# A change to a kernel

A Trainium2 kernel in raw Bass. Each change is traced through the code before it is run; then its result is given, and at the end why.

## The inputs

From the reference program:

~~~python
kernel_name = 'mk_vit_tower_d1_tok_img768_r4_859951'
~~~

The reference program's inputs, by name, type and shape:

~~~text
x: float32 [16, 3, 112, 112]
L0_tok_conv_w: float32 [192, 3, 16, 16]
L0_tok_conv_b: float32 [192]
L0_tok_pos_table: float32 [1024, 192]
L0_attn_W_Q: float32 [12, 192, 64]
L0_attn_b_Q: float32 [12, 64]
L0_attn_W_K: float32 [12, 192, 64]
L0_attn_b_K: float32 [12, 64]
L0_attn_W_V: float32 [12, 192, 64]
L0_attn_b_V: float32 [12, 64]
L0_attn_W_O: float32 [12, 64, 192]
L0_attn_b_O: float32 [192]
L0_ffn_gate_w: float32 [8, 192]
L0_ffn_w13: float32 [8, 1024, 192]
L0_ffn_w2: float32 [8, 192, 512]
L0_ffn_norm_w: float32 [8, 192]
~~~

## The kernel

This version passes the check below. Parts that the changes do not touch are left out, as marked.

~~~python
from contextlib import ExitStack
import numpy as np
import concourse.bass as bass
from concourse import mybir
IMAGES, CHANNELS, SIDE, PATCH = 16, 3, 112, 16
PER_SIDE = SIDE // PATCH
TOK = PER_SIDE * PER_SIDE
D = 192
DA, DR = 128, 64
HEADS, DH = 12, 64
QKV = HEADS * DH
HP = HEADS // 2
EXPERTS, TOPK, HID = 8, 2, 512
N = IMAGES * TOK
CAP = -(-5 * TOPK * N // (4 * EXPERTS))
GRID = 32
PT = 2 * TOK
PAIRS = IMAGES // 2
PH = 4
SLOT = 64
EVEN = TOK + 1
KC = CHANNELS * PATCH * PATCH // 128
STRIDE = 256
EROWS = (CAP + 1) // 2
EC = 2 * EROWS
JT = HID // 128
XW = D + 4
LAID = 112
ONCHIP = ((EXPERTS - 2, 1), (EXPERTS - 1, 0), (EXPERTS - 1, 1))
PARTS = 2
QUARTERS = 4
FAR = float(1 << 20)
# ... lines 33 to 39 stand in the diff
    parts = nc.dram_tensor("parts", [TOPK * N + EXPERTS * STRIDE, D], f32, kind="Internal").ap()
    with ExitStack() as ctx:
        def sb(name, shape, dt=f32):
            return ctx.enter_context(nc.sbuf_tensor(name, shape, dt))
        def sem(name):
            return ctx.enter_context(nc.semaphore(name))
# ... lines 46 to 63 stand in the diff
        filler = sb("filler", [128, 512], bf16)
        xp = sb("xp", [128, PH, KC, PT])
        h = sb("h", [PT, PAIRS, D])
# ... lines 67 to 69 left out
        qT = sb("qT", [128, HP, PH, 2, SLOT])
        kT = sb("kT", [128, HP, PH, 2, TOK])
        v = sb("v", [128, PH, QKV])
        stats = sb("stats", [PT, 2, 6])
        mv = sb("mv", [PT, 2, 2])
        ve = sb("ve", [PT, 2])
# ... lines 76 to 86 stand in the diff
        stats2 = sb("stats2", [PT, 2, 6])
        mv2 = sb("mv2", [PT, 2, 2])
        ve2 = sb("ve2", [PT, 2, 2])
        scale2 = sb("scale2", [PT, PH, 2])
        shift2 = sb("shift2", [PT, PH, 2])
        bscale = sb("bscale", [PT, PH, 2])
        row = sb("row", [PT, 2, TOPK, XW])
        top = sb("top", [PT, 2, 8])
        topi = sb("topi", [PT, 2, 8], u32)
        oneh = sb("oneh", [PT, 2, TOPK, EXPERTS])
        both = sb("both", [PT, 2, EXPERTS], bf16)
        seen = sb("seen", [PT, EXPERTS], bf16)
        gap = sb("gap", [PT, 2])
        ratio = sb("ratio", [PT, 2])
        picked = sb("picked", [PT, TOPK, EXPERTS])
        place = sb("place", [PT, TOPK])
        far = sb("far", [PT, TOPK])
        first = sb("first", [PT, 2, TOPK])
        slotf = sb("slotf", [PT, TOPK])
        slot = sb("slot", [PT, PH, TOPK], u32)
        wsum = sb("wsum", [PT, 1])
        share = sb("share", [PT, 2, TOPK])
        csum = sb("csum", [PT, 1])
        base = sb("base", [PT, PAIRS, D])
# ... lines 111 to 117 stand in the diff
        zeA = sb("zeA", [128, 2, 2, EC], f32r)
        zeR = sb("zeR", [128, 2, EC], f32r)
        tokens_row = sb("tokens_row", [EROWS, N])
# ... lines 121 to 126 left out
        hT = vflat[:, 0:2 * JT * EC].rearrange("p (j t n) -> p j t n", j=2, t=JT)
        sg = vflat[:, 2 * JT * EC:2 * JT * EC + 4 * EC].rearrange("p (k n) -> p k n", k=4)
        qflat = qT[:].rearrange("p a b c d -> p (a b c d)")
# ... lines 130 to 136 stand in the diff
        ld_w = [sem(f"ld_w{j}") for j in range(2)]
        ld_d = [sem(f"ld_d{j}") for j in range(2)]
        ld_e = [sem(f"ld_e{j}") for j in range(2)]
        y_zeroed, all_zeroed, filler_ready = (sem(x) for x in ("y_zeroed", "all_zeroed", "filler_ready"))
        conv_done, yt_done, v_done, qk_done = (sem(x) for x in ("conv_done", "yt_done", "v_done", "qk_done"))
        s_done, pt_done, z_done, wo_done = (sem(x) for x in ("s_done", "pt_done", "z_done", "wo_done"))
        h2t_done, lg_done, before_done = (sem(x) for x in ("h2t_done", "lg_done", "before_done"))
# ... lines 144 to 151 stand in the diff
        both_ready, gap_ready, ratio_ready = (sem(x) for x in ("both_ready", "gap_ready", "ratio_ready"))
        before_read, slot_ready, seen_ready, base_ready = (sem(x) for x in ("before_read", "slot_ready", "seen_ready", "base_ready"))
        scattered = [[sem(f"scattered{a}{k}") for k in range(TOPK)] for a in range(2)]
        dve_seq, pool_seq = sem("dve_seq"), sem("pool_seq")
        et_done, gu_done, down_done = sem("et_done"), sem("gu_done"), sem("down_done")
        zehi_ready, zelo_ready, sg_ready, hT_ready = (sem(x) for x in ("zehi_ready", "zelo_ready", "sg_ready", "hT_ready"))
        ehi_ready, elo_ready, toke_ready, ye_ready = (sem(x) for x in ("ehi_ready", "elo_ready", "toke_ready", "ye_ready"))
        sent = [[sem(f"sent{j}{r}") for r in range(2)] for j in range(2)]
        ld_numbers = sem("ld_numbers")
        ld_part = [[sem(f"ld_part{k}{b}") for b in range(PARTS)] for k in range(TOPK)]
        member_ready, yohi_ready, yolo_ready, combined = (sem(x) for x in ("member_ready", "yohi_ready", "yolo_ready", "combined"))
        out_ready, stored = sem("out_ready"), sem("stored")
        CA = KC // 2
        FIRST, LAST = range(PH), range(PH, PAIRS)
        block = ctx.enter_context(nc.Block())
        def conv_bank(p):
# ... lines 168 to 174 stand in the diff
            return (s + PH + 2,) if -2 <= s < 2 else ()
        def quarter(t, b):
            n = PAIRS // QUARTERS
            return t[b * n * PT:(b + 1) * n * PT, :].rearrange("(p q) d -> q p d", q=PT)
        def quarter_of(t, b):
            n = PAIRS // QUARTERS
# ... lines 181 to 190 left out
        def _(sp):
# ... lines 192 to 195 left out
            def load_slots(e, j):
                sp.dma_start(xe[:, j], slots[bass.ds(e * STRIDE, STRIDE), :].rearrange("(p two) d -> p two d", two=2)).then_inc(ld_e[j], 16)
            sp.dma_start(convw[:, 0:CA], conv_w[:, 0:CA]).then_inc(ld_conv[0], 16)
            sp.dma_start(xp[:, 0], patches[0]).then_inc(ld_x[0], 16)
            sp.dma_start(convw[:, CA:KC], conv_w[:, CA:KC]).then_inc(ld_conv[1], 16)
            for p in FIRST[1:]:
                sp.dma_start(xp[:, p], patches[p]).then_inc(ld_x[p], 16)
            for w in range(3):
                sp.dma_start(raw[:, w * 2 * QKV:(w + 1) * 2 * QKV], w_qkv[w]).then_inc(ld_qkv[w], 16)
# ... lines 205 to 218 stand in the diff
            for j in range(2):
                load_w2(j, j)
            sp.dma_start(tokens_row[:], numbers).then_inc(ld_numbers, 16)
            for a in range(2):
                for k in range(TOPK):
                    sp.wait_ge(scattered[a][k], 16 * PAIRS // 2)
# ... lines 225 to 247 left out
        def _(pe):
            mm = nc.tensor.matmul
            def conv(p):
# ... lines 251 to 255 left out
                for c in range(KC):
                    if p == 0 and c % CA == 0:
                        pe.wait_ge(ld_conv[c // CA], 16)
                    last = mm(ps[0:PT, conv_bank(p), 0:D], xp[:, p % PH, c, :], convw[:, c, :], start=(c == 0), stop=(c == KC - 1))
# ... lines 260 to 272 left out
            def values(p):
# ... lines 274 to 278 left out
                for j in range(2):
# ... lines 280 to 285 left out
                    last = mm(o, yR[:, q, :], wqkv[:, 2, 1, 1, c], start=False, stop=True)
                last.then_inc(v_done, 1)
            def queries_keys(half):
                pe.wait_ge(ylo_ready, PH * (half + 1))
                for n in range(2 * HP):
                    w, hp = n // HP, n % HP
# ... lines 292 to 304 left out
                    mm(o, wqkv[:, w, 0, 0, c], tokens(yA[:, 0]), start=True, stop=False)
                    mm(o, wqkv[:, w, 0, 0, c], tokens(yA[:, 1]), start=False, stop=False)
                    mm(o, wqkv[:, w, 1, 0, c], tokens(yA[:, 0]), start=False, stop=False)
                    mm(o, wqkv[:, w, 0, 1, c], tokens(yR[:]), start=False, stop=False)
                    mm(o, wqkv[:, w, 1, 1, c], tokens(yR[:]), start=False, stop=True).then_inc(qk_done, 1)
            def scores(p):
                if p >= 1:
                    pe.wait_ge(sm_ready, p)
                for hp in range(HP):
                    if p % PH == 0:
# ... lines 315 to 325 stand in the diff
                pe.wait_ge(v_ready, p + 1)
                for hp in range(HP):
                    last = nc.tensor.transpose(ps[:, 2 + hp // 3, (hp % 3) * 128:(hp % 3 + 1) * 128],
                                               prob[:, p % 2, 2 * hp:2 * hp + 2].rearrange("p a t -> p (a t)"), ident[:])
                last.then_inc(pt_done, 1)
            def outputs(p):
                pe.wait_ge(pt_ready, p + 1)
                if p >= 1:
                    pe.wait_ge(z_ready, p)
                for hp in range(HP):
                    for i in range(2):
                        r = slice(SLOT * i, SLOT * (i + 1))
                        for a in range(2):
                            hd = 2 * hp + a
                            last = mm(ps[DH * a:DH * (a + 1), 4 + i, hp * TOK:(hp + 1) * TOK], v[r, p % PH, DH * hd:DH * (hd + 1)], probT[r, hp, a, :],
                                      start=True, stop=True)
                last.then_inc(z_done, 1)
            def project(p):
                pe.wait_ge(z_ready, p + 1)
# ... lines 345 to 356 stand in the diff
                for c in range(2):
                    last = nc.tensor.transpose(ps[0:D // 2, 6, 256 + c * PT:256 + (c + 1) * PT], h2[:, p % PH, c * D // 2:(c + 1) * D // 2], ident[0:PT, 0:PT])
                last.then_inc(h2t_done, 1)
            def logits(p):
                pe.wait_ge(h2T_ready, p + 1)
                if p >= 1:
                    pe.wait_ge(before_read, p)
                else:
                    pe.wait_ge(ylo_ready, PH + 2)
                for c in range(2):
                    last = mm(ps[0:PT, 7, 256:256 + EXPERTS], h2T[:, c, :], gatec[:, c, :], start=(c == 0), stop=(c == 1))
# ... lines 368 to 374 left out
            def bias_values():
# ... lines 376 to 380 left out
                for c in range(2):
                    last = mm(ps[0:D // 2, 7, 256:256 + EXPERTS], mean[:], gatew[:, c, :], start=(c == 0), stop=(c == 1))
                last.then_inc(bo_done, 1)
            def keep_busy(n, bank):
                for _ in range(n):
                    mm(ps[:, bank, :], filler[:, 0:128], filler[:], start=True, stop=True)
            pe.wait_ge(filler_ready, 1)
            keep_busy(8, 0)
            for p in FIRST:
                conv(p)
                if p == PH - 2:
                    pe.wait_ge(ld_columns, 16)
# ... lines 393 to 395 left out
            keep_busy(8, conv_bank(0))
            transpose_y(PH - 1)
            keep_busy(6, conv_bank(0))
# ... lines 399 to 404 stand in the diff
                if in_pairs(s + 2) and s != PH - 2:
                    scores(s + 2)
                if s in (0, 1, 2):
# ... lines 408 to 410 left out
                if in_pairs(s - 1):
                    project(s - 1)
                if in_pairs(s - 2):
# ... lines 414 to 418 left out
                if s == PH - 2:
                    transpose_y(PAIRS - 1)
                if in_pairs(s):
                    outputs(s)
                if in_pairs(s - 1):
                    transpose_h2(s - 1)
                if in_pairs(s - 2):
                    count_before(s - 2)
# ... lines 427 to 433 stand in the diff
            def transpose_x(e, j):
                for r in range(2):
                    c = r * EROWS
                    nc.tensor.transpose(ps[:, j, c:c + EROWS], xe[0:EROWS, j, r, 0:DA], ident[0:EROWS, 0:EROWS])
                    last = nc.tensor.transpose(ps[0:DR, j, EC + c:EC + c + EROWS], xe[0:EROWS, j, r, DA:D], ident[0:EROWS, 0:EROWS])
                last.then_inc(et_done, 1)
            def gate_up(e):
# ... lines 441 to 443 left out
                for jt in range(JT):
                    if e >= 1:
                        pe.wait_ge(hT_ready, JT * (e - 1) + jt + 1)
                    for u in range(2):
# ... lines 448 to 455 left out
                        last = mm(o, wsp[:, j, 1, 1, w], zeR[:, j, :], start=False, stop=True)
                    last.then_inc(gu_done, 1)
            def down(e):
# ... lines 459 to 461 left out
                for r in range(2):
# ... lines 463 to 466 left out
                    for jt in range(JT):
                        last = mm(ps[0:EROWS, 6 + r, 0:D], hT[:, j, jt, r * EROWS:(r + 1) * EROWS], w2s[:, j, jt, :],
# ... lines 469 to 474 left out
            def combine(i):
# ... lines 476 to 480 left out
                for p in range(PAIRS):
                    o = ps[0:PT, p // 2, (p % 2) * D:(p % 2 + 1) * D]
                    mm(o, member[:, i, p * PT:(p + 1) * PT], yo[:, i, 0, :], start=(i == 0 and p % 2 == 0), stop=False)
                    last = mm(o, member[:, i, p * PT:(p + 1) * PT], yo[:, i, 1, :], start=False, stop=(i == len(ONCHIP) - 1 and p % 2 == 1))
# ... lines 485 to 499 left out
        @block.scalar
        def _(act):
            A = nc.scalar.activation
# ... lines 503 to 508 stand in the diff
                A(yA[:, 0, q, :].rearrange("q (i s) -> q i s", i=2)[:, :, 0:TOK], ps[:, bank, 0:PT].rearrange("q (i t) -> q i t", i=2), ACT.Copy)
                A(yR[0:DR, q, :].rearrange("q (i s) -> q i s", i=2)[:, :, 0:TOK], ps[0:DR, bank, 128:128 + PT].rearrange("q (i t) -> q i t", i=2),
                  ACT.Copy).then_inc(yhi_ready, 1)
            def queries_keys(half, some):
                for n in some:
                    w, hp = n // HP, n % HP
                    act.wait_ge(qk_done, 2 * HP * half + n + 1)
# ... lines 516 to 522 left out
            def diagonal(p):
# ... lines 524 to 526 left out
                A(probT[:].rearrange("k (b h) a t -> k b (h a) t", b=2), ps[:, 2:4, 0:384].rearrange("k b (h q) -> k b h q", q=SLOT)[:, :, :, 0:TOK],
                  ACT.Copy).then_inc(pt_ready, 1)
            def weigh_second(p):
                act.wait_ge(gap_ready, p + 1)
                if p >= 2:
                    act.wait_ge(bscale_ready, p - 1)
# ... lines 533 to 542 stand in the diff
            def outputs(p):
# ... lines 544 to 550 stand in the diff
                    act.wait_ge(ld_rowwise, 16)
                if p >= 2:
                    for k in range(TOPK):
                        act.wait_ge(scattered[p % 2][k], 16 * (p // 2))
                A(row[:, p % 2, :, 0:D], h2[:, p % PH, None, :].to_broadcast([PT, TOPK, D]), ACT.Identity, scale=scale2[:, p % PH, 1:2],
                  bias=shift2[:, p % PH, 1:2])
                A(row[:, p % 2, :, D + 1:D + 3], tno[:, p], ACT.Copy).then_inc(row_ready, 1)
# ... lines 558 to 562 left out
            def bases_of(p):
                act.wait_ge(bscale_ready, p + 1)
                A(base[:, p, :], h2[:, p % PH, :], ACT.Identity, scale=bscale[:, p % PH, 0:1], bias=bscale[:, p % PH, 1:2]).then_inc(base_ready, 1)
            def split_hi(e, c):
                j = e % 2
                if c == 0:
                    act.wait_ge(ld_w[j], 16 * (e // 2 + 1))
                A(wsp[:, j, 0, c, :], raw13[j][:, c * W13:(c + 1) * W13], ACT.Copy).then_inc(ehi_ready, 1)
# ... lines 571 to 578 left out
            act.wait_ge(ld_columns, 16)
            act.wait_ge(all_zeroed, 1)
            queries_keys(0, range(HP))
            A(bvx[:], bv[:, :, None].to_broadcast([128, HP, PT]), ACT.Copy).then_inc(bvx_ready, 1)
            for s in STEPS:
                if in_pairs(s):
# ... lines 585 to 612 stand in the diff
            def x_hi(e):
                j = e % 2
                act.wait_ge(et_done, e + 1)
                A(zeA[:, j, 0, :], ps[:, j, 0:EC], ACT.Copy, scale=raw13[j][:, 2 * W13:2 * W13 + 1])
                A(zeR[0:DR, j, :], ps[0:DR, j, EC:2 * EC], ACT.Copy, scale=raw13[j][0:DR, 2 * W13 + 1:2 * W13 + 2]).then_inc(zehi_ready, 1)
            def silu(e, jt):
# ... lines 619 to 621 left out
                A(sg[:, jt, :], ps[:, 2 + jt, 0:EC], ACT.Silu).then_inc(sg_ready, 1)
            def weigh(e):
                j = e % 2
                act.wait_ge(toke_ready, e + 1)
                for r in range(2):
                    act.wait_ge(down_done, 2 * e + r + 1)
                    if (e, r) in ONCHIP:
                        A(yo[:, ONCHIP.index((e, r)), 0, :], ps[0:EROWS, 6 + r, 0:D], ACT.Copy, scale=cwe[:, e, r:r + 1]).then_inc(yohi_ready, 1)
                        continue
# ... lines 631 to 637 stand in the diff
                silu(0, jt)
            for e in range(EXPERTS - 2):
                for jt in range(JT):
                    silu(e + 1, jt)
                    if jt < 2:
                        split_hi(e + 2, jt)
# ... lines 644 to 653 left out
        def _(pool):
            P = nc.gpsimd
# ... lines 656 to 677 left out
            def scales2(p):
# ... lines 679 to 681 left out
                P.tensor_scalar(ve2[:, a, 0:1], mv2[:, a, 1:2], 1.0, LN_EPS, ALU.mult, ALU.add).then_inc(pool_seq, 1)
                P.tensor_scalar(ve2[:, a, 1:2], mv2[:, a, 1:2], RMS_GAIN, RMS_BIAS, ALU.mult, ALU.add).then_inc(pool_seq, 1)
                P.tensor_scalar(shift2[:, q, 0:1], mv2[:, a, 0:1], -1.0, 0.0, ALU.mult, ALU.add).then_inc(pool_seq, 1)
                pool.wait_ge(pool_seq, n + 3)
                P.tensor_tensor(scale2[:, q, :], ve2[:, a, :], mhalf[:], ALU.pow).then_inc(pool_seq, 1)
                n += 4
                pool.wait_ge(pool_seq, n)
                P.tensor_tensor(shift2[:, q, 1:2], shift2[:, q, 0:1], scale2[:, q, 1:2], ALU.mult).then_inc(scale2_ready, 1)
            def biased(p):
# ... lines 691 to 699 stand in the diff
                if p == 0:
                    pool.wait_ge(zeroed, 16 * (EXPERTS + 1))
                for k in range(TOPK):
                    P.indirect_dma_start(slots, bass.IndirectOffsetOnAxis(slot[:, p % PH, k:k + 1], 0), row[:, p % 2, k, :], None,
                                         bounds_check=EXPERTS * STRIDE - 1, oob_is_err=False).then_inc(scattered[p % 2][k], 16)
            for p in FIRST:
                norm(p)
            for s in STEPS:
                for p in embedded(s - 1):
# ... lines 709 to 724 stand in the diff
                        continue
                    pool.wait_ge(toke_ready, e + 1)
                    pool.wait_ge(ye_ready, 2 * e + r + 1)
                    P.indirect_dma_start(parts, bass.IndirectOffsetOnAxis(toke[:, e, r:r + 1], 0), ye[0:EROWS, e % 2, r, :], None,
                                         bounds_check=TOPK * N + EXPERTS * STRIDE - 1, oob_is_err=True).then_inc(sent[e % 2][r], 16)
        @block.vector
        def _(dve):
            V = nc.vector
            n = 0
            def mark(ins):
                nonlocal n
                n += 1
                ins.then_inc(dve_seq, 1)
                return n
            def then(ins):
                dve.wait_ge(dve_seq, mark(ins))
# ... lines 741 to 751 left out
            def y_lo(p):
# ... lines 753 to 756 left out
                V.tensor_tensor(two(yA[:, 1, q, :])[:, :, 0:TOK], two(ps[:, bank, 0:PT]), two(yA[:, 0, q, :].bitcast(f32))[:, :, 0:TOK], ALU.subtract)
                V.tensor_tensor(two(yR[DR:128, q, :])[:, :, 0:TOK], two(ps[0:DR, bank, 128:128 + PT]), two(yR[0:DR, q, :].bitcast(f32))[:, :, 0:TOK],
                                ALU.subtract).then_inc(ylo_ready, 1)
            def keys(half, some):
                for hp in some:
                    m = HP + hp
                    dve.wait_ge(qk_done, 2 * HP * half + m + 1)
                    o = ps[:, (0, 1, 4, 5)[m % 4], 0:2 * PH * EVEN].rearrange("q (s t) -> q s t", t=EVEN)
# ... lines 765 to 789 stand in the diff
                if in_pairs(p):
                    dve.wait_ge(wo_done, p + 1)
# ... lines 792 to 794 left out
                    V.tensor_tensor(h2[:, p % PH, :], ps[0:PT, 6, 0:D], h[:, p, :], ALU.add).then_inc(h2_ready, 1)
                if in_pairs(r):
                    dve.wait_ge(lg_done, r + 1)
                    largest = mark(V.max(top[:, a, :], lg))
                if in_pairs(p):
                    dve.wait_ge(h2_ready, p + 1)
                    if p >= 2:
                        dve.wait_ge(scale2_ready, p - 1)
                    moments = mark(V.bn_stats(stats2[:, p % 2, :], h2[:, p % PH, :]))
                if in_pairs(r):
# ... lines 805 to 811 stand in the diff
                    V.bn_aggr(mv2[:, p % 2, :], stats2[:, p % 2, :]).then_inc(mv2_ready, 1)
                if in_pairs(r):
                    dve.wait_ge(index_ready, r + 1)
                    if r >= 2:
                        dve.wait_ge(seen_ready, r - 1)
                    onehot = mark(V.tensor_tensor(oneh[:, a], eno[:], topi[:, a, 0:TOPK, None].to_broadcast([PT, TOPK, EXPERTS]), ALU.is_equal))
# ... lines 818 to 863 stand in the diff
                last = V.tensor_tensor(wsp[:, j, 1, half, :], raw13[j][:, half * W13:(half + 1) * W13], wsp[:, j, 0, half, :].bitcast(f32), ALU.subtract)
                if half:
                    last.then_inc(elo_ready, 1)
            def split_qkv(w, c):
                dve.wait_ge(whi_ready, w + 1)
                last = V.tensor_tensor(wqkv[:, w, 1, c, :], raw[:, (2 * w + c) * QKV:(2 * w + c + 1) * QKV], wqkv[:, w, 0, c, :].bitcast(f32), ALU.subtract)
                if c:
                    last.then_inc(wlo_ready, 1)
            dve.wait_ge(ld_rowwise, 16)
# ... lines 873 to 888 left out
                    split_qkv(w, c)
            dve.wait_ge(ld_columns, 16)
# ... lines 891 to 919 stand in the diff
            def x_lo(e):
                j = e % 2
                dve.wait_ge(ld_e[j], 16 * (e // 2 + 1))
                V.tensor_copy(cwe[:, e, :], xe[0:EROWS, j, :, D])
                V.tensor_copy(toke[:, e, :], xe[0:EROWS, j, :, D + 1]).then_inc(toke_ready, 1)
                dve.wait_ge(zehi_ready, e + 1)
                V.scalar_tensor_tensor(zeA[:, j, 1, :], ps[:, j, 0:EC], raw13[j][:, 2 * W13:2 * W13 + 1], zeA[:, j, 0, :].bitcast(f32), ALU.mult, ALU.subtract)
                V.scalar_tensor_tensor(zeR[DR:128, j, :], ps[0:DR, j, EC:2 * EC], raw13[j][0:DR, 2 * W13 + 1:2 * W13 + 2], zeR[0:DR, j, :].bitcast(f32),
                                       ALU.mult, ALU.subtract).then_inc(zelo_ready, 1)
            def gated(e, jt):
                dve.wait_ge(sg_ready, JT * e + jt + 1)
                V.tensor_tensor(hT[:, e % 2, jt, :], sg[:, jt, :], ps[:, 2 + jt, EC:2 * EC], ALU.mult).then_inc(hT_ready, 1)
# ... lines 932 to 971 left out
def kernel(x, L0_tok_conv_w, L0_tok_conv_b, L0_tok_pos_table, L0_attn_W_Q, L0_attn_b_Q, L0_attn_W_K, L0_attn_b_K,
# ... lines 973 to 975 left out
    A = np.asarray
# ... lines 977 to 985 left out
    def qkv(w):
        return parts(A(w).transpose(1, 0, 2).reshape(D, QKV))
    def head_bias(b):
        return A(b).reshape(HP, 128).T
    w13 = [np.concatenate([parts(A(L0_ffn_w13)[e].T), parts(A(L0_ffn_norm_w)[e][:, None])], axis=1) for e in range(EXPERTS)]
    blank = np.zeros((EXPERTS * STRIDE, XW), np.float32)
    blank[:, D + 1] = TOPK * N + np.arange(EXPERTS * STRIDE)
    blank[:, D + 2] = -1.0
# ... lines 994 to 1000 stand in the diff
    arrays = {
        "patches": px,
        "conv_w": A(L0_tok_conv_w).reshape(D, KC, 128).transpose(2, 1, 0),
        "w_qkv": np.stack([qkv(L0_attn_W_Q), qkv(L0_attn_W_K), qkv(L0_attn_W_V)]),
# ... lines 1005 to 1014 stand in the diff
    }
    nc = bacc.Bacc("TRN2", target_bir_lowering=False, num_devices=1)
    feed, args = {}, []
    for name, a in arrays.items():
        feed[name] = np.ascontiguousarray(a)
        args.append(nc.dram_tensor(name, feed[name].shape, mybir.dt.from_np(feed[name].dtype), kind="ExternalInput").ap())
    out = nc.dram_tensor("out", (N, D), mybir.dt.float32, kind="ExternalOutput").ap()
    vit_block(nc, *args, out)
    got = run_bass_kernel_spmd(nc, [feed], core_ids=[0])
    return got.results[0]["out"].reshape(IMAGES, TOK, D)
~~~

## The check

Each version is built for the chip and then run in the instruction-level simulator with its race detector on. The run must end, and the outputs must be finite and agree with the reference within bounds. A version can fail by a data race, a semaphore race, a deadlock, NaN or inf, wrong values, a read of memory that it has not written, or a refusal by the build. The simulator fills memory that was never written with NaN and refuses most reads of bytes that still belong to an earlier tile.

## Change 1, to the kernel above

~~~diff
--- before.py
+++ after.py
@@ -33,7 +33,7 @@
 LN_EPS, RMS_EPS = 1e-5, 1e-6
 RMS_GAIN, RMS_BIAS = 1.0 + RMS_EPS / 4, LN_EPS * RMS_EPS / 4
 IGNORE = -100000.0
-def vit_block(nc, patches, conv_w, w_qkv, w_o, w13, w2, by_column, by_row, before, blank, zeros, numbers, out):
+def vit_block(nc, patches, conv_w, w_qkv, w_o, w13, w2, by_column, by_row, before, masking, blank, zeros, numbers, out):
     f32, f32r, bf16, u32 = mybir.dt.float32, mybir.dt.float32r, mybir.dt.bfloat16, mybir.dt.uint32
     ALU, ACT, AX = mybir.AluOpType, mybir.ActivationFunctionType, mybir.AxisListType
     slots = nc.dram_tensor("slots", [EXPERTS * STRIDE, XW], f32, kind="Internal").ap()
@@ -46,18 +46,19 @@
         convw = sb("convw", [128, KC, D])
         raw = sb("raw", [128, 3 * 2 * QKV])
         wqkv = sb("wqkv", [128, 3, 2, 2, QKV], f32r)
-        wos = sb("wos", [128, 2, HP, D], f32r)
-        columns = sb("columns", [128, 128 + 3 * HP + 2 * EXPERTS + TOK])
+        wo = sb("wo", [128, HP, D])
+        columns = sb("columns", [128, 128 + 3 * HP + 2 * EXPERTS])
         ident = columns[:, 0:128]
         bq, bk, bv = (columns[:, 128 + w * HP:128 + (w + 1) * HP] for w in range(3))
         gatew = columns[0:D // 2, 128 + 3 * HP:128 + 3 * HP + 2 * EXPERTS].rearrange("q (c e) -> q c e", c=2)
-        mask = columns[:, 128 + 3 * HP + 2 * EXPERTS:]
         rowwise = sb("rowwise", [PT, 3 * D + TOPK * EXPERTS + 2 * TOPK * PAIRS])
         posb, convb, bo = (rowwise[:, w * D:(w + 1) * D] for w in range(3))
         eno = rowwise[:, 3 * D:3 * D + TOPK * EXPERTS].rearrange("q (k e) -> q k e", k=TOPK)
         tno = rowwise[:, 3 * D + TOPK * EXPERTS:].rearrange("q (p k c) -> q p k c", k=TOPK, c=2)
         earlier = sb("earlier", [PT, PT], bf16)
         ones = sb("ones", [PT, PT], bf16)
+        masks = sb("masks", [128, 128 + 3 * PT], bf16)
+        identb, causal = masks[:, 0:128], masks[:, 128:128 + 3 * PT]
         mhalf = sb("mhalf", [PT, 2])
         mean = sb("mean", [D // 2, D // 2])
         gatec = sb("gatec", [D // 2, 2, EXPERTS])
@@ -76,11 +77,11 @@
         rstd = sb("rstd", [PT, 2])
         sm = sb("sm", [128, 2, HEADS, TOK])
         prob = sb("prob", [128, 2, HEADS, SLOT])
-        smax = sb("smax", [128, 2, HEADS])
+        smax = sb("smax", [128, HEADS])
         ssum = sb("ssum", [128, 2, HEADS])
         srec = sb("srec", [128, 2, HEADS])
         probT = sb("probT", [128, HP, 2, TOK])
-        zs = sb("zs", [128, 2, 2, HP, PT], f32r)
+        zs = sb("zs", [128, 2, HP, PT])
         bvx = sb("bvx", [128, HP, PT])
         h2 = sb("h2", [PT, PH, D])
         h2T = sb("h2T", [D // 2, 2, PT])
@@ -111,7 +112,6 @@
         W13 = 2 * HID
         RAW = 2 * W13 + 2
         raw13 = [raw[:, j * RAW:(j + 1) * RAW] for j in range(2)]
-        wo = raw[:, 0:HP * D].rearrange("q (c d) -> q c d", c=HP)
         wsp = wqkv[:].rearrange("q w s c n -> q (w s c n)")[:, 0:8 * W13].rearrange("q (j s c n) -> q j s c n", j=2, s=2, c=2)
         cwe = sb("cwe", [EROWS, EXPERTS, 2])
         toke = sb("toke", [EROWS, EXPERTS, 2], u32)
@@ -130,7 +130,7 @@
         ye = qflat[:, 0:4 * D].rearrange("p (j r d) -> p j r d", j=2, r=2)
         part = sb("part", [PT, TOPK, PAIRS, D])
         ps = ctx.enter_context(nc.psum_tensor("ps", [128, 8, 512], f32))
-        ld_columns, ld_rowwise, ld_before, ld_wo, zeroed = (sem(x) for x in ("ld_columns", "ld_rowwise", "ld_before", "ld_wo", "zeroed"))
+        ld_columns, ld_rowwise, ld_before, ld_masks, ld_wo, zeroed = (sem(x) for x in ("ld_columns", "ld_rowwise", "ld_before", "ld_masks", "ld_wo", "zeroed"))
         ld_conv = [sem(f"ld_conv{j}") for j in range(2)]
         ld_x = [sem(f"ld_x{p}") for p in range(PH)]
         ld_qkv = [sem(f"ld_qkv{w}") for w in range(3)]
@@ -144,8 +144,8 @@
         h_ready, mv_ready, rstd_ready, y_ready, hb_ready = (sem(x) for x in ("h_ready", "mv_ready", "rstd_ready", "y_ready", "hb_ready"))
         yhi_ready, ylo_ready, v_ready, q_ready = (sem(x) for x in ("yhi_ready", "ylo_ready", "v_ready", "q_ready"))
         k_ready, whi_ready, wlo_ready = (sem(x) for x in ("k_ready", "whi_ready", "wlo_ready"))
-        sm_ready, smax_ready, sx_ready, exp_ready, p_ready = (sem(x) for x in ("sm_ready", "smax_ready", "sx_ready", "exp_ready", "p_ready"))
-        pt_ready, zhi_ready, z_ready, wohi_ready, wo_ready = (sem(x) for x in ("pt_ready", "zhi_ready", "z_ready", "wohi_ready", "wo_ready"))
+        sm_ready, exp_ready, p_ready = (sem(x) for x in ("sm_ready", "exp_ready", "p_ready"))
+        pt_ready, z_ready = (sem(x) for x in ("pt_ready", "z_ready"))
         h2_ready, mv2_ready, scale2_ready, index_ready = (sem(x) for x in ("h2_ready", "mv2_ready", "scale2_ready", "index_ready"))
         h2T_ready, row_ready, bscale_ready = (sem(x) for x in ("h2T_ready", "row_ready", "bscale_ready"))
         bvx_ready, bo_done, bo_ready = (sem(x) for x in ("bvx_ready", "bo_done", "bo_ready"))
@@ -168,7 +168,7 @@
             return PH + p if p < PH else 6
         def yt_bank(p):
             return p if p < PH else 7 if p < PAIRS - 2 else p % 2
-        STEPS = range(-2, PAIRS + 2)
+        STEPS = range(-2, PAIRS + 3)
         def in_pairs(p):
             return 0 <= p < PAIRS
         def embedded(s):
@@ -205,14 +205,11 @@
             for p in FIRST:
                 sp.wait_ge(conv_done, p + 1)
                 sp.dma_start(xp[:, p], patches[PH + p]).then_inc(ld_x[p], 16)
-            sp.wait_ge(wlo_ready, 1)
-            sp.dma_start(wo, w_o).then_inc(ld_wo, 16)
+            sp.dma_start(wo[:], w_o).then_inc(ld_wo, 16)
             for e in range(EXPERTS):
                 sp.dma_start(slots[e * STRIDE:(e + 1) * STRIDE, :], blank[e * STRIDE:(e + 1) * STRIDE, :]).then_inc(zeroed, 16)
             sp.dma_start(parts[0:TOPK * N, :].rearrange("(q n) d -> q (n d)", q=LAID), zeros).then_inc(zeroed, 16)
             sp.wait_ge(wlo_ready, 3)
-            sp.wait_ge(wo_ready, 1)
-            sp.wait_ge(bo_done, 1)
             for j in range(2):
                 load_w13(j, j)
             sp.wait_ge(conv_done, PAIRS)
@@ -315,11 +312,13 @@
                         if hp == 0:
                             pe.wait_ge(q_ready, HP * (p // PH + 1))
                         pe.wait_ge(k_ready, HP * (p // PH) + max(hp + 1, 3))
+                    if hp % 3 == 0:
+                        mm(ps[:, hp // 3, 0:3 * PT], identb, causal, start=True, stop=False)
                     for i in range(2):
                         c = (hp % 3) * PT + i * TOK
                         for a in range(2):
                             r = slice(DH * a, DH * (a + 1))
-                            last = mm(ps[r, hp // 3, c:c + TOK], qT[r, hp, p % PH, i, :], kT[r, hp, p % PH, i, :], start=True, stop=True)
+                            last = mm(ps[r, hp // 3, c:c + TOK], qT[r, hp, p % PH, i, :], kT[r, hp, p % PH, i, :], start=False, stop=(hp % 3 == 2 and i == 1))
                 last.then_inc(s_done, 1)
             def transpose_p(p):
                 pe.wait_ge(p_ready, p + 1)
@@ -345,12 +344,8 @@
                 if p >= 1:
                     pe.wait_ge(h2T_ready, p)
                 pe.wait_ge(h_ready, PAIRS - 1 if p == 0 else PAIRS)
-                if p == 0:
-                    pe.wait_ge(wo_ready, 1)
                 for c in range(HP):
-                    mm(ps[0:PT, 6, 0:D], zs[:, p % 2, 0, c, :], wos[:, 0, c, :], start=(c == 0), stop=False)
-                    mm(ps[0:PT, 6, 0:D], zs[:, p % 2, 0, c, :], wos[:, 1, c, :], start=False, stop=False)
-                    last = mm(ps[0:PT, 6, 0:D], zs[:, p % 2, 1, c, :], wos[:, 0, c, :], start=False, stop=(c == HP - 1))
+                    last = mm(ps[0:PT, 6, 0:D], zs[:, p % 2, c, :], wo[:, c, :], start=(c == 0), stop=(c == HP - 1))
                 last.then_inc(wo_done, 1)
             def transpose_h2(p):
                 pe.wait_ge(h2_ready, p + 1)
@@ -399,6 +394,7 @@
             pe.wait_ge(all_zeroed, 1)
             queries_keys(0)
             pe.wait_ge(ld_before, 16)
+            pe.wait_ge(ld_masks, 16)
             for s in STEPS:
                 if in_pairs(s):
                     transpose_p(s)
@@ -427,7 +423,7 @@
                 for p in embedded(s):
                     conv(p)
                 if s >= PAIRS - 1:
-                    keep_busy((6, 4, 22)[s - PAIRS + 1], 3)
+                    keep_busy((6, 6, 6, 18)[s - PAIRS + 1], 3)
                 if s == PH - 2:
                     queries_keys(1)
                     scores(s + 2)
@@ -503,6 +499,7 @@
             act.dma_start(columns[:], by_column).then_inc(ld_columns, 16)
             act.dma_start(rowwise[:], by_row).then_inc(ld_rowwise, 16)
             act.dma_start(earlier[:], before).then_inc(ld_before, 16)
+            act.dma_start(masks[:], masking).then_inc(ld_masks, 16)
             def y_hi(p):
                 act.wait_ge(yt_done, p + 1)
                 q, bank = p % PH, yt_bank(p)
@@ -533,10 +530,10 @@
                 act.wait_ge(scale2_ready, p + 1)
                 A(ratio[:, p % 2:p % 2 + 1], gap[:, p % 2:p % 2 + 1], ACT.Exp, scale=scale2[:, p % PH, 0:1]).then_inc(ratio_ready, 1)
             def exponentials(p):
-                act.wait_ge(sx_ready, p + 1)
+                act.wait_ge(sm_ready, p + 1)
                 if p >= 2:
                     act.wait_ge(pt_done, p - 1)
-                A(prob[:, p % 2, :, 0:TOK], sm[:, p % 2], ACT.Exp).then_inc(exp_ready, 1)
+                A(prob[:, p % 2, :, 0:TOK], sm[:, p % 2], ACT.Exp, scale=DH ** -0.5).then_inc(exp_ready, 1)
             def values(p):
                 act.wait_ge(v_done, p + 1)
                 A(v[:, p % PH, :].rearrange("r (j n) -> r j n", j=2), ps[:, 2:4, 0:384], ACT.Copy).then_inc(v_ready, 1)
@@ -544,7 +541,7 @@
                 act.wait_ge(z_done, p + 1)
                 if p >= 2:
                     act.wait_ge(wo_done, p - 1)
-                A(zs[:, p % 2, 0].rearrange("q h (i t) -> q i h t", i=2), ps[:, 4:6, 0:HP * TOK].rearrange("q i (h t) -> q i h t", t=TOK), ACT.Copy).then_inc(zhi_ready, 1)
+                A(zs[:, p % 2].rearrange("q h (i t) -> q i h t", i=2), ps[:, 4:6, 0:HP * TOK].rearrange("q i (h t) -> q i h t", t=TOK), ACT.Copy).then_inc(z_ready, 1)
             def rows(p):
                 act.wait_ge(scale2_ready, p + 1)
                 if p == 0:
@@ -585,28 +582,28 @@
                     diagonal(s)
                 if s in (0, 1, 2):
                     y_hi(PH + s)
-                if in_pairs(s - 3):
-                    bases_of(s - 3)
                 if in_pairs(s - 2):
                     rows(s - 2)
-                if in_pairs(s - 2):
-                    weigh_second(s - 2)
+                if s in (PAIRS - 2, PAIRS - 1):
+                    split_hi(s - PAIRS + 2, 0)
+                if in_pairs(s + 2) and s != PH - 2:
+                    exponentials(s + 2)
                 if in_pairs(s + 1):
                     values(s + 1)
-                if s == -2:
-                    act.wait_ge(ld_wo, 16)
-                    A(wos[:, 0], wo, ACT.Copy).then_inc(wohi_ready, 1)
-                if in_pairs(s + 2) and s != PH - 2:
-                    exponentials(s + 2)
                 if s == PH - 2:
                     y_hi(PAIRS - 1)
                 if in_pairs(s):
                     outputs(s)
+                if s == PAIRS:
+                    split_hi(1, 1)
                 if in_pairs(s - 1):
                     transposed_h2(s - 1)
-                if s in (PAIRS - 2, PAIRS - 1):
-                    for c in range(2):
-                        split_hi(s - PAIRS + 2, c)
+                if in_pairs(s - 2):
+                    weigh_second(s - 2)
+                if in_pairs(s - 3):
+                    bases_of(s - 3)
+                if s == PAIRS - 2:
+                    split_hi(0, 1)
                 if s == PH - 2:
                     queries_keys(1, range(HP))
                     exponentials(s + 2)
@@ -631,7 +628,6 @@
                     if e >= 2:
                         act.wait_ge(sent[j][r], 16 * (e // 2))
                     A(ye[0:EROWS, j, r, :], ps[0:EROWS, 6 + r, 0:D], ACT.Copy, scale=cwe[:, e, r:r + 1]).then_inc(ye_ready, 1)
-            bases_of(PAIRS - 1)
             for e in range(2):
                 x_hi(e)
             for jt in range(JT):
@@ -691,9 +687,6 @@
                 pool.wait_ge(y_ready, p + 1)
                 pool.wait_ge(bo_ready, 1)
                 P.tensor_tensor(h[:, p, :], h[:, p, :], bo[:], ALU.add).then_inc(hb_ready, 1)
-            def shift(p):
-                pool.wait_ge(smax_ready, p + 1)
-                P.tensor_tensor(sm[:, p % 2], sm[:, p % 2], smax[:, p % 2, :, None].to_broadcast([128, HEADS, TOK]), ALU.subtract).then_inc(sx_ready, 1)
             def scatter(p):
                 pool.wait_ge(row_ready, p + 1)
                 pool.wait_ge(slot_ready, p + 1)
@@ -709,16 +702,13 @@
                     norm(p)
                 if in_pairs(s):
                     biased(s)
-                if in_pairs(s + 2) and s != PH - 2:
-                    shift(s + 2)
+                if in_pairs(s - 3):
+                    scatter(s - 3)
                 if in_pairs(s - 1):
                     scales2(s - 1)
                 if in_pairs(s - 2):
                     pool.wait_ge(before_done, s - 1)
                     P.tensor_tensor(seen[:], seen[:], both[:, s % 2, :], ALU.add).then_inc(seen_ready, 1)
-                    scatter(s - 2)
-                if s == PH - 2:
-                    shift(s + 2)
             for e in range(EXPERTS):
                 for r in range(2):
                     if (e, r) in ONCHIP:
@@ -765,25 +755,20 @@
                     V.tensor_scalar(kT[:, hp].rearrange("q p i t -> q (p i) t"), o[:, :, 0:TOK], bk[:, hp:hp + 1], None, ALU.add).then_inc(k_ready, 1)
             def soften(p):
                 a = p % 2
+                masked = ps[:, 0:2, 0:3 * PT].rearrange("q b (h t) -> q b h t", t=TOK)
+                largest = smax[:].rearrange("q (b h) -> q b h", b=2)
                 dve.wait_ge(s_done, p + 1)
+                then(V.reduce_max(largest, masked, AX.X))
                 if p >= 2:
                     dve.wait_ge(exp_ready, p - 1)
-                for b in range(2):
-                    last = V.scalar_tensor_tensor(sm[:, a, 6 * b:6 * b + 6, :], ps[:, b, 0:3 * PT].rearrange("q (h t) -> q h t", t=TOK), DH ** -0.5,
-                                                  mask[:, None, :].to_broadcast([128, 6, TOK]), ALU.mult, ALU.add)
-                last.then_inc(sm_ready, 1)
-                dve.wait_ge(sm_ready, p + 1)
-                V.reduce_max(smax[:, a, :], sm[:, a], AX.X).then_inc(smax_ready, 1)
+                V.tensor_tensor(sm[:, a].rearrange("q (b h) t -> q b h t", b=2), masked, largest[:, :, :, None].to_broadcast([128, 2, 6, TOK]),
+                                ALU.subtract).then_inc(sm_ready, 1)
             def normalise(p):
                 a = p % 2
                 dve.wait_ge(exp_ready, p + 1)
                 then(V.reduce_sum(ssum[:, a, :], prob[:, a, :, 0:TOK], AX.X))
                 then(V.reciprocal(srec[:, a, :], ssum[:, a, :]))
                 V.tensor_tensor(prob[:, a, :, 0:TOK], prob[:, a, :, 0:TOK], srec[:, a, :, None].to_broadcast([128, HEADS, TOK]), ALU.mult).then_inc(p_ready, 1)
-            def outputs_lo(p):
-                dve.wait_ge(zhi_ready, p + 1)
-                V.tensor_tensor(zs[:, p % 2, 1].rearrange("q h (i t) -> q i h t", i=2), ps[:, 4:6, 0:HP * TOK].rearrange("q i (h t) -> q i h t", t=TOK),
-                                zs[:, p % 2, 0].rearrange("q h (i t) -> q i h t", i=2).bitcast(f32), ALU.subtract).then_inc(z_ready, 1)
             def residual_and_choose(p, r):
                 a = r % 2
                 lg = ps[0:PT, 7, 256:256 + EXPERTS]
@@ -805,7 +790,7 @@
                     dve.wait_ge(dve_seq, largest)
                     if r >= 2:
                         dve.wait_ge(ratio_ready, r - 1)
-                    V.tensor_tensor(gap[:, a:a + 1], top[:, a, 1:2], top[:, a, 0:1], ALU.subtract).then_inc(gap_ready, 1)
+                    V.tensor_scalar(gap[:, a:a + 1], top[:, a, 1:2], top[:, a, 0:1], None, ALU.subtract).then_inc(gap_ready, 1)
                     V.max_index(topi[:, a, :], top[:, a, :], lg).then_inc(index_ready, 1)
                 if in_pairs(p):
                     dve.wait_ge(dve_seq, moments)
@@ -818,46 +803,34 @@
                     V.tensor_scalar(first[:, a, :], topi[:, a, 0:TOPK], float(STRIDE), None, ALU.mult)
                     dve.wait_ge(dve_seq, onehot)
                     V.tensor_tensor(both[:, a, :], oneh[:, a, 0, :], oneh[:, a, 1, :], ALU.add).then_inc(both_ready, 1)
-                    dve.wait_ge(ratio_ready, r + 1)
-                    then(V.tensor_scalar(wsum[:], ratio[:, a:a + 1], 1.0, None, ALU.add))
-                    then(V.reciprocal(share[:, a, 0:1], wsum[:]))
-                    then(V.tensor_tensor(share[:, a, 1:2], share[:, a, 0:1], ratio[:, a:a + 1], ALU.mult))
-            def place_and_normalise(r, z, p):
-                a, q, b = r % 2, r % PH, p % 2
-                if in_pairs(r):
-                    dve.wait_ge(before_done, r + 1)
-                    V.tensor_tensor(picked[:], oneh[:, a], ps[0:PT, 7, 264:264 + EXPERTS][:, None, :].to_broadcast([PT, TOPK, EXPERTS]), ALU.mult).then_inc(before_read, 1)
-                if in_pairs(z):
-                    outputs_lo(z)
-                if in_pairs(r):
-                    dve.wait_ge(before_read, r + 1)
-                    placed = mark(V.reduce_sum(place[:], picked[:], AX.X))
-                if in_pairs(p):
-                    dve.wait_ge(exp_ready, p + 1)
-                    summed = mark(V.reduce_sum(ssum[:, b, :], prob[:, b, :, 0:TOK], AX.X))
-                if in_pairs(r):
-                    dve.wait_ge(dve_seq, placed)
-                    V.tensor_scalar(far[:], place[:], float(CAP), FAR, ALU.is_ge, ALU.mult)
-                    slotted = mark(V.tensor_tensor(slotf[:], first[:, a, :], place[:], ALU.add))
-                if in_pairs(p):
-                    dve.wait_ge(dve_seq, summed)
-                    inverse = mark(V.reciprocal(srec[:, b, :], ssum[:, b, :]))
-                if in_pairs(r):
-                    if r >= 2:
-                        for k in range(TOPK):
-                            dve.wait_ge(scattered[a][k], 16 * (r // 2))
-                    weighted = mark(V.scalar_tensor_tensor(row[:, a, :, D], place[:], float(CAP), share[:, a, :], ALU.is_lt, ALU.mult))
-                    dve.wait_ge(dve_seq, slotted)
-                    V.tensor_tensor(slot[:, q, :], slotf[:], far[:], ALU.add).then_inc(slot_ready, 1)
-                if in_pairs(p):
-                    dve.wait_ge(dve_seq, inverse)
-                    V.tensor_tensor(prob[:, b, :, 0:TOK], prob[:, b, :, 0:TOK], srec[:, b, :, None].to_broadcast([128, HEADS, TOK]), ALU.mult).then_inc(p_ready, 1)
-                if in_pairs(r):
-                    dve.wait_ge(dve_seq, weighted)
-                    then(V.reduce_sum(csum[:], row[:, a, :, D], AX.X))
-                    dve.wait_ge(scale2_ready, r + 1)
-                    V.tensor_scalar(bscale[:, q, 0:1], csum[:], scale2[:, q, 0:1], 1.0, ALU.mult, ALU.add)
-                    V.scalar_tensor_tensor(bscale[:, q, 1:2], csum[:], scale2[:, q, 0:1], shift2[:, q, 0:1], ALU.mult, ALU.mult).then_inc(bscale_ready, 1)
+            def place_rows(r):
+                a, q = r % 2, r % PH
+                dve.wait_ge(before_done, r + 1)
+                V.tensor_tensor(picked[:], oneh[:, a], ps[0:PT, 7, 264:264 + EXPERTS][:, None, :].to_broadcast([PT, TOPK, EXPERTS]), ALU.mult).then_inc(before_read, 1)
+                dve.wait_ge(ratio_ready, r + 1)
+                total = mark(V.tensor_scalar(wsum[:], ratio[:, a:a + 1], 1.0, None, ALU.add))
+                dve.wait_ge(before_read, r + 1)
+                placed = mark(V.reduce_sum(place[:], picked[:], AX.X))
+                dve.wait_ge(dve_seq, total)
+                halves = mark(V.reciprocal(share[:, a, 0:1], wsum[:]))
+                dve.wait_ge(dve_seq, placed)
+                V.tensor_scalar(far[:], place[:], float(CAP), FAR, ALU.is_ge, ALU.mult)
+                slotted = mark(V.tensor_tensor(slotf[:], first[:, a, :], place[:], ALU.add))
+                dve.wait_ge(dve_seq, halves)
+                shared = mark(V.tensor_scalar(share[:, a, 1:2], ratio[:, a:a + 1], share[:, a, 0:1], None, ALU.mult))
+                if r >= 2:
+                    for k in range(TOPK):
+                        dve.wait_ge(scattered[a][k], 16 * (r // 2))
+                dve.wait_ge(dve_seq, slotted)
+                filed = mark(V.tensor_tensor(slot[:, q, :], slotf[:], far[:], ALU.add))
+                dve.wait_ge(dve_seq, shared)
+                V.scalar_tensor_tensor(row[:, a, :, D], place[:], float(CAP), share[:, a, :], ALU.is_lt, ALU.mult).then_inc(slot_ready, 1)
+                dve.wait_ge(dve_seq, filed)
+                dve.wait_ge(slot_ready, r + 1)
+                then(V.reduce_sum(csum[:], row[:, a, :, D], AX.X))
+                dve.wait_ge(scale2_ready, r + 1)
+                V.tensor_scalar(bscale[:, q, 0:1], csum[:], scale2[:, q, 0:1], 1.0, ALU.mult, ALU.add)
+                V.scalar_tensor_tensor(bscale[:, q, 1:2], csum[:], scale2[:, q, 0:1], shift2[:, q, 0:1], ALU.mult, ALU.mult).then_inc(bscale_ready, 1)
             def split_lo(e, half):
                 j = e % 2
                 dve.wait_ge(ehi_ready, 2 * e + half + 1)
@@ -891,29 +864,31 @@
             dve.wait_ge(all_zeroed, 1)
             keys(0, range(HP))
             for s in STEPS:
+                if s == PH - 1:
+                    normalise(PH)
+                if in_pairs(s - 3):
+                    place_rows(s - 3)
                 if in_pairs(s + 2) and s != PH - 2:
                     soften(s + 2)
-                if s == -2:
-                    dve.wait_ge(wohi_ready, 1)
-                    V.tensor_tensor(wos[:, 1], wo, wos[:, 0].bitcast(f32), ALU.subtract).then_inc(wo_ready, 1)
                 for p in embedded(s - 1):
                     norm(p)
-                if s == PH - 1:
-                    normalise(PH)
                 if s == -1:
                     dve.wait_ge(bo_done, 1)
                     V.tensor_tensor(bo[:], ps[0:PT, 7, 0:D], bo[:], ALU.add)
                     V.tensor_tensor(gatec[:], gatew, ps[0:D // 2, 7, None, 256:256 + EXPERTS].to_broadcast([D // 2, 2, EXPERTS]), ALU.subtract).then_inc(bo_ready, 1)
                 if s in (0, 1, 2):
                     y_lo(PH + s)
+                if s == PAIRS - 1:
+                    split_lo(0, 0)
                 residual_and_choose(s - 1, s - 2)
                 if s == PH - 2:
                     y_lo(PAIRS - 1)
-                place_and_normalise(s - 2, s, s + 2 if s != PH - 2 else PAIRS)
+                if in_pairs(s + 2) and s != PH - 2:
+                    normalise(s + 2)
                 for p in embedded(s):
                     embed(p)
-                if s in (PAIRS - 2, PAIRS - 1):
-                    split_lo(0, s - PAIRS + 2)
+                if s == PAIRS - 1:
+                    split_lo(0, 1)
                 if s == PH - 2:
                     keys(1, range(HP))
                     soften(s + 2)
@@ -994,7 +969,7 @@
     row_of = np.arange(TOPK * N, dtype=np.float32).reshape(TOPK, PAIRS, PT).transpose(2, 1, 0)
     number = np.stack([row_of, row_of % N], axis=-1).reshape(PT, 2 * TOPK * PAIRS)
     causal = np.zeros((128, TOK), np.float32)
-    tri = np.where(np.arange(TOK)[:, None] >= np.arange(TOK), 0.0, IGNORE)
+    tri = np.where(np.arange(TOK)[:, None] >= np.arange(TOK), 0.0, IGNORE * DH ** 0.5)
     causal[0:TOK], causal[SLOT:SLOT + TOK] = tri, tri
     gate = np.zeros((128, 2 * EXPERTS), np.float32)
     gate[0:D // 2] = A(L0_ffn_gate_w).T.reshape(2, D // 2, EXPERTS).transpose(1, 0, 2).reshape(D // 2, 2 * EXPERTS)
@@ -1005,10 +980,11 @@
         "w_o": A(L0_attn_W_O).reshape(HP, 128, D).transpose(1, 0, 2),
         "w13": np.stack(w13),
         "w2": A(L0_ffn_w2).transpose(0, 2, 1).reshape(EXPERTS, JT, 128, D).transpose(0, 2, 1, 3),
-        "by_column": np.concatenate([np.eye(128, dtype=np.float32), head_bias(L0_attn_b_Q), head_bias(L0_attn_b_K), head_bias(L0_attn_b_V), gate, causal], axis=1),
+        "by_column": np.concatenate([np.eye(128, dtype=np.float32), head_bias(L0_attn_b_Q), head_bias(L0_attn_b_K), head_bias(L0_attn_b_V), gate], axis=1),
         "by_row": np.concatenate([pos, rows(L0_tok_conv_b), rows(L0_attn_b_O), rows(np.tile(np.arange(EXPERTS, dtype=np.float32), TOPK)),
                                   number], axis=1),
         "before": np.triu(np.ones((PT, PT), np.float32), 1).astype(mybir.dt.np(mybir.dt.bfloat16)),
+        "masking": np.concatenate([np.eye(128), np.tile(causal, (1, 2 * 3))], axis=1).astype(mybir.dt.np(mybir.dt.bfloat16)),
         "blank": blank,
         "zeros": np.zeros((LAID, TOPK * N * D // LAID), np.float32),
         "numbers": np.broadcast_to(np.arange(N, dtype=np.float32), (EROWS, N)),
~~~

### Trace

1. The hunks, in order.
 - Signature: gains `masking`.
 - Buffers: `wos` and the `wo` alias of `raw` go. `wo` becomes its own [128, 6, 192] tile, `columns` loses 49 columns, `masks` [128, 422] bf16 is added, `smax` has one slot, and `zs` is fp32 without the hi/lo dim.
 - Semaphores: `ld_masks` comes. `smax_ready`, `sx_ready`, `zhi_ready`, `wohi_ready`, `wo_ready` go.
 - `STEPS` runs -2..10.
 - SP: drops three waits round `w_o` and `load_w13`.
 - PE: mask matmul in banks 0 and 1, one matmul per chunk in `project`, `ld_masks` wait, `keep_busy` tuple of four.
 - ACT: `masks` load, `exponentials` scaled, `outputs` writes fp32 `zs`, calls reordered.
 - Pool: `shift` goes, `scatter` moves to s-3.
 - DVE: `soften` rewritten, `outputs_lo` gone, `place_rows` at s-3.
 - Host: mask scaled and moved to `masking`.

2. Shapes and space. PT = 98, so `masks` is 128 + 294 = 422 columns, and the host builds 128 + 6*49 = 422. `columns` is 128+18+16 = 162, equal to the host's concatenation. The dict order patches..before, masking, blank matches the signature. Space shrinks: `wos` was 9216 bytes and `wo` is 4608; `zs` falls from 9408 to 4704; `masks` adds 844. It closes.

3. Mask matmul: does the accumulation keep the mask? `mm(ps[:, hp // 3, 0:3 * PT], identb, causal, start=True, stop=False)` has K=128, M=128, N=294, both operands bf16, and output inside one bank. The Trainium skill's PSUM page says a first matmul clears the bits of the bank on the written quadrants and sets those it writes; later ones without the flag add. The scores for hp 0..2 land on rows 0:64 and 64:128, columns 0:294, with start=False, so all add. No later start=True falls in the same bank before hp=3, which is bank 1. Columns whose own last write has stop=False keep their sums, since that flag has no effect on data, and the last matmuls of each bank, on rows 0:64 and 64:128, have stop=True. For padded q rows 49..63 the mask is 0, as before.

4. Is bank 0 or 1 still in use at the mask write? For p=0, q_ready>=6 and k_ready>=3 are waited at hp=0; keys m=6,7,8 use banks 4,5,0, so bank 0 is free. At hp=3, k_ready>=4 covers m=9 in bank 1. The mask matmul stands after those waits. For p>=1 `pe.wait_ge(sm_ready, p)` applies, and sm_ready is now on the subtract, the last PSUM reader in `soften`. For p=4, k_ready 9 and 10 work the same way. The mask bytes are covered by `pe.wait_ge(ld_masks, 16)` ahead of the loop. Closed.

5. `soften`: `then(V.reduce_max(largest, masked, AX.X))` waits its own mark before `smax` is read. The subtract has one PSUM input and one SBUF broadcast, three free dims [2,6,49]; the removed `outputs_lo` used three. `sm` slot reuse waits exp_ready >= p-1. `smax` has one slot, and only VectorE uses it: the next reduce waits s_done >= p+1, which PE `scores(p)` gives after its wait for sm_ready >= p, the increment on the previous subtract. Values: -100000*8 plus a score, minus the row maximum, times 1/8 in Exp is 0; unmasked elements give exp((s-max)/8). -800000 rounded to bf16 remains far below. Good.

6. `zs` and `wo`: ACT `outputs(p)` waits z_done and wo_done >= p-1 and now increments z_ready itself, after the only read of banks 4 and 5. PE `outputs(p)` waits z_ready >= p; `project` waits p+1. Both operands are fp32, as in `conv`. Who waits ld_wo for the new `wo`? ACT's wait is removed. The old SP wait on bo_done, guarding `raw`, indicates that `bias_values` reads `wo`; its opening lines are left out. A PE wait there would also order `project`, which comes later on that queue. The printed lines do not contradict this.

7. `raw` overwritten by `load_w13`: readers of `raw` are the qkv splits, covered by `sp.wait_ge(wlo_ready, 3)`; `wo` no longer lies there, so the wo_ready and bo_done waits are not needed. The earlier `w_o` load into its own tile meets no older reader.

8. `split_hi` on `wsp` over `wqkv`: (0,0), (0,1) at s=6, (1,0) at s=7, (1,1) at s=8, so ehi_ready counts stay in order 1..4. Hi of e=0 is columns 0:2048, of e=1 4096:6144, all in w=0 or 1, last read by `queries_keys(1)` at s=2. The w=2 part begins at 6144. `split_lo(0, half)` writes 2048:4096 and waits 1, then 2. Closed.

9. `place_rows(r)` at DVE step r+3. Its before_done r+1 comes from PE step r+2, ratio_ready r+1 from ACT `weigh_second(r)` at step r+2, scale2_ready from Pool step r+1. For r>=2 scatter(r-2) is Pool step r+1. PE `logits(r+1)` at step r+3 waits before_read r+1, which DVE gives at the start of that step. First trip s=3: `normalise(4)` waits exp_ready 5, given at the end of ACT step 2, then `place_rows(0)`. Middle s=5: `place_rows(2)` waits scattered[0] >= 16, from scatter(0) at Pool step 3. Last s=10: `place_rows(7)`, `scatter(7)`, `bases_of(7)`. No cycle appears.

10. ACT order: `rows(s-2)` at the top waits scattered from `scatter(s-4)`, Pool step s-1. `weigh_second(s-2)` waits gap_ready from DVE step s, whose `residual_and_choose` no longer waits for ratio_ready r+1, and bscale_ready s-3 from `place_rows(s-4)` at step s-1. At s=2, `y_hi(7)` needs PE past `logits(0)`, which needs h2T_ready 1 from step 1. Closed.

11. Inside `place_rows`: are RAW waits complete? Marks run total, placed, halves, slotted, shared, filed in program order. `far` precedes slotted, and the `slot` add waits slotted. `row[..., D]` waits shared; `csum` waits slot_ready r+1, set by that write. slot_ready is on the weight write, after the `slot` add; on a strict FIFO engine its completion covers both for `scatter`. Slots: `oneh`, `first`, `share` have two, reused at step r+4. `bscale[q]` reuse follows `bases_of(r-4)`, before `weigh_second(r)` on ACT.

12. Bank 7: `logits` start=True only comes after before_read, so the counts at 264:272 have been read. The `transpose_y` uses for p=4,5 end before ylo_ready 6. `keep_busy` in bank 3: at s=7 `outputs(7)` has waited pt_ready 8, and indices 0..3 fit the tuple for s=7..10.

13. Weighing: no fault follows from the printed lines. The riskiest new access is the full-bank mask write in banks 0 and 1, closed by `pe.wait_ge(sm_ready, p)` and the k_ready wait. What remains open is the ld_wo wait in left-out lines. The forecast is a pass.

Verdict before the run: it passes the check (chance of passing: 85 in 100).

### Result

The version passed the check.

## Why change 1 passed

A near version failed with a data race:

~~~text
PsumBankConflict: PSUM bank conflict (core 0): DVE READ(ps) and the earlier PE WRITE(ps) both use PSUM bank 0, partitions 0-31, and nothing orders them: the earlier instruction is PE instruction #115 and engine DVE is only synchronized with PE instructions through #99.
Prior Instruction I-297 :  PE Matmult wait:S[ld_masks]>=16 out=[dt.float32@ps_set:[[4096, 128], [1, 294]]] in=[dt.bfloat16@masks_set+128:[[422, 128], [1, 294]], dt.bfloat16@masks_set:[[422, 128], [1, 128]]] start_tensor_calc=True stop_tensor_calc=False tile_size=(128, 128) tile_position=(0, 0) 
[cut]
~~~

From that version to this one:

~~~diff
--- before.py
+++ after.py
@@ -309,10 +309,10 @@
                     pe.wait_ge(sm_ready, p)
                 for hp in range(HP):
-                    if hp % 3 == 0:
-                        mm(ps[:, hp // 3, 0:3 * PT], identb, causal, start=True, stop=False)
                     if p % PH == 0:
                         if hp == 0:
                             pe.wait_ge(q_ready, HP * (p // PH + 1))
                         pe.wait_ge(k_ready, HP * (p // PH) + max(hp + 1, 3))
+                    if hp % 3 == 0:
+                        mm(ps[:, hp // 3, 0:3 * PT], identb, causal, start=True, stop=False)
                     for i in range(2):
                         c = (hp % 3) * PT + i * TOK
@@ -893,9 +893,4 @@
                     keys(1, range(HP))
                     soften(s + 2)
-            dve.wait_ge(v_done, PAIRS)
-            for k in range(TOPK):
-                dve.wait_ge(scattered[1][k], 16 * PAIRS // 2)
-            for half in range(2):
-                split_lo(1, half)
             def x_lo(e):
                 j = e % 2
~~~

The weakest place is the first mask matmul of `scores(0)`. `keys(0, range(HP))` still drains PSUM bank by bank: with `(0, 1, 4, 5)[m % 4]`, m=6..11 use banks 4, 5, 0, 1, 4, 5. Bank 0 is read for m=8, the third key block, and bank 1 for m=9, the fourth.

`pe.wait_ge(k_ready, HP * (p // PH) + max(hp + 1, 3))` demands 3 before hp=0 and 4 before hp=3. The mask matmul stands after it, so both reads have finished before each bank is overwritten.

In the near version the mask came before those waits. The other hunk only takes out VectorE work that stands after the step loop, later on that queue than the reads at p=0. The message shows it carrying `wait:S[ld_masks]>=16`, the wait just ahead of the step loop, so it is the mask of p=0. A VectorE read of bank 0 is ordered with PE only through #99, while the mask is #115. The reader is likely the m=8 `V.tensor_scalar` in `keys`, since the message does not name it.

The deciding rule is the Trainium skill's PSUM page: two engines on one bank and quadrant need ordering. The message applies the same rule. For p=4 the near version is exposed in the same way: `sm_ready` of 4 comes from `soften(3)`, before `keys(1, range(HP))` reads banks 0 and 1. For the remaining p, `pe.wait_ge(sm_ready, p)` stands ahead of the mask in both versions and suffices. The simulator pass shows nothing about a chip run, which was not run.

The trace in hindsight. The forecast was right. Step 4 decided it: banks 4, 5, 0 for m=6, 7, 8, `k_ready` of 3 and then 4, and the mask placed after those waits. The near version's message confirms that exactly this order matters. One detail of step 11 is false: `share` is now written only in `place_rows`, so its slot is reused at step r+5, not r+4; the conclusion stands, since that is later still. Step 6 rested on left-out lines for the `ld_wo` wait before `wo` is read; the pass settles that for the simulator. Step 4 did not spell out that `yt_bank` gives banks 0 and 1 to p=6 and 7, though the `q_ready` and `k_ready` waits at p=4 cover those reads too. Step 10's freedom from a cycle is likewise borne out by the run.

To carry over. When an initialising matmul over a whole PSUM bank is put ahead of existing matmuls, check that it stands after every wait that frees that bank, above all on the first trip, where another phase's reads may still be draining.
